# A change to a kernel

A Trainium2 kernel in Tile for eight cores. Each change is traced through the code before it is run; then its result is given, and at the end why.

## The inputs

From the reference program:

~~~python
kernel_name = 'mk_xattn_ffn_d1_seqx_r8_a23d23'
~~~

The reference program's inputs, by name, type and shape, before any split over the cores:

~~~text
x: bfloat16 [32, 64, 128]
ctx_1024: bfloat16 [32, 64, 128]
fside_BxSx3_0: bfloat16 [32, 64, 3]
L0_xattn_Wq: bfloat16 [128, 128]
L0_xattn_bq: bfloat16 [128]
L0_xattn_Wk: bfloat16 [128, 128]
L0_xattn_bk: bfloat16 [128]
L0_xattn_Wv: bfloat16 [128, 128]
L0_xattn_bv: bfloat16 [128]
L0_xattn_Wo: bfloat16 [128, 128]
L0_xattn_bo: bfloat16 [128]
L0_xattn_dist_emb: bfloat16 [33, 16]
L0_ffn_gate_wi: bfloat16 [128, 512]
L0_ffn_gate_bi: bfloat16 [512]
L0_ffn_gate_wo: bfloat16 [512, 128]
L0_ffn_gate_bo: bfloat16 [128]
L0_ffn_exp_wi: bfloat16 [8, 128, 512]
L0_ffn_exp_bi: bfloat16 [8, 512]
L0_ffn_exp_wo: bfloat16 [8, 512, 128]
L0_ffn_exp_bo: bfloat16 [8, 128]
~~~

## The kernel

This version passes the check below.

~~~python
import contextlib
import math
import ml_dtypes
import numpy as np
from concourse import bass, mybir
BF = mybir.dt.bfloat16
F16 = mybir.dt.float16
F32 = mybir.dt.float32
I32 = mybir.dt.int32
ACTF = mybir.ActivationFunctionType
ALU = mybir.AluOpType
AX = mybir.AxisListType
ET = mybir.EngineType
SELU_L = 1.0507009873554805
SELU_A = 1.6732632423543772
NB = 4
L = 64
D = 128
H = 16
HD = 8
E = 8
F = 512
FC = 4
NTOK = NB * L
C = 32
ISQ = 1.0 / math.sqrt(HD)
def input_shard_spec():
    ax = ("core_a", "core_b", "hbm")
    return {
        "x": (ax, None, None),
        "ctx_1024": (ax, None, None),
        "fside_BxSx3_0": (ax, None, None),
    }
def _consts():
    p = np.arange(128)
    thr = ((p % 32) + 1.0) ** 2 * (25.0 / 1024.0)
    h8 = (p[:, None] // HD) % 8 == np.arange(8)[None, :]
    mks = p[:, None] // 32 == np.arange(4)[None, :]
    iota = np.broadcast_to(np.arange(1, C + 1) - 512.0, (128, C))
    return np.concatenate(
        [thr[:, None], -(thr * (1 - 2.0 ** -21))[:, None], mks, h8, iota], axis=1
    ).astype(np.float32)
def bc(ap, axis, n):
    v = ap.unsqueeze(axis)
    shape = list(v.shape)
    shape[axis] = n
    return v.to_broadcast(shape)
def kernel(tc, ins, outs):
    nc = tc.nc
    out = outs[0]
    x, ctx, fs = ins["x"], ins["ctx_1024"], ins["fside_BxSx3_0"]
    de = ins["L0_xattn_dist_emb"]
    colf_d = nc.inline_tensor(_consts(), name="c_colf")
    DVE, ACT, PE, POOL = nc.vector, nc.scalar, nc.tensor, nc.gpsimd
    with (
        tc.sbuf_pool(name="c", bufs=1) as cp,
        tc.sbuf_pool(name="w", bufs=3) as wp,
        tc.psum_pool(name="ps", bufs=4) as pp,
        tc.manual_schedule(),
    ):
        def ct_(shape, dt, name):
            return cp.tile(shape, dt, name=name)
        def bank(name, pool=pp, tag="s"):
            return pool.tile([128, 512], F32, name=name, tag=tag)
        pq = ct_([128, 2, L, 3], BF, "pq")
        pk = ct_([128, 2, 3], BF, "pk")
        xt = ct_([128, 2, D], BF, "xt")
        xp = ct_([128, 2, D], BF, "xp")
        ct = ct_([128, 2, D], BF, "ct")
        colf = ct_([128, 14 + C], F32, "colf")
        Wq, Wk, Wv, Wo = [ct_([D, D], BF, n) for n in ("Wq", "Wk", "Wv", "Wo")]
        emb = ct_([128, 2 * H], BF, "emb")
        bz = ct_([128, 9, D], BF, "bz")
        brow = bz[:, 0:4, :]
        gbo, gbi, ebi, ebo, e0 = [bz[:, 4 + i, :] for i in range(5)]
        gwi = ct_([D, F], BF, "gwi")
        gwo = ct_([D, FC, D], BF, "gwo")
        ewi = ct_([D, E, F], BF, "ewi")
        ewo = ct_([D, E, FC, D], BF, "ewo")
        z = ct_([128, 512], BF, "z")
        DVE.memset(z[:], 0.0)
        DVE.memset(bz[:].rearrange("p a b -> p (a b)"), 0.0)
        DVE.memset(e0[0:1], 1.0)
        e0c = bc(e0, 1, 2)
        bkd = ct_([128, 2, 2, 64], BF, "bkd")
        DVE.memset(bkd[:].rearrange("p a b c -> p (a b c)"), 0.0)
        def pairv(ap):
            return ap[:, :, :].rearrange("b s d -> (b s) d").rearrange("(a p) d -> p a d", p=128)
        fsf = fs[:, :, :].rearrange("b k c -> (b k c)")
        sld, gld = nc.sync.dma_start, nc.gpsimd.dma_start
        n3 = L * 3
        fsb = fsf.rearrange("(a b f) -> b a f", b=2, f=n3)
        pqv = [pq[64 * hb:64 * hb + 64].rearrange("p a k c -> p a (k c)") for hb in range(2)]
        sld(out=pqv[0], in_=bc(fsb[0], 0, 64))
        sld(out=pk[:], in_=fsf.rearrange("(a p c) -> p a c", p=128, c=3))
        sld(out=xt[:], in_=pairv(x))
        sld(out=ct[:], in_=pairv(ctx))
        sld(out=Wk[:], in_=ins["L0_xattn_Wk"][:, :])
        sld(out=Wv[:], in_=ins["L0_xattn_Wv"][:, :])
        sld(out=colf[:], in_=colf_d[:, :])
        sld(out=Wq[:], in_=ins["L0_xattn_Wq"][:, :])
        sld(out=brow[0:1, 0, :], in_=ins["L0_xattn_bq"][:].unsqueeze(0))
        sld(out=Wo[:], in_=ins["L0_xattn_Wo"][:, :])
        sld(out=gwi[:], in_=ins["L0_ffn_gate_wi"][:, :])
        sld(out=gwo[:], in_=ins["L0_ffn_gate_wo"][:, :].rearrange("(c p) h -> p c h", c=FC))
        sld(out=brow[0:1, 3, :], in_=ins["L0_xattn_bo"][:].unsqueeze(0))
        bvb = ct_([128, 1], BF, "bvb")
        bvr = ct_([128, 128], BF, "bvr")
        sld(out=bvb[:], in_=ins["L0_xattn_bv"][:].rearrange("(p o) -> p o", o=1))
        sld(out=gbi[0:FC], in_=ins["L0_ffn_gate_bi"][:].rearrange("(c p) -> c p", c=FC))
        sld(out=gbo[0:1], in_=ins["L0_ffn_gate_bo"][:].unsqueeze(0))
        sld(out=ebi[0:E * FC], in_=ins["L0_ffn_exp_bi"][:, :].rearrange("e (c p) -> (e c) p", c=FC))
        sld(out=ebo[0:E], in_=ins["L0_ffn_exp_bo"][:, :])
        sld(out=xp[:].rearrange("p a d -> p (a d)"), in_=x[:, :, :].rearrange("b s d -> (b s d)").rearrange("(p f) -> p f", p=128))
        for g in range(2):
            e2 = slice(4 * g, 4 * g + 4)
            sld(out=ewi[:, e2, :], in_=ins["L0_ffn_exp_wi"][e2, :, :].rearrange("e h f -> h e f"))
            sld(out=ewo[:, e2], in_=ins["L0_ffn_exp_wo"][e2, :, :].rearrange("e (c p) h -> p e c h", c=FC))
        lna = ct_([128, 1], F32, "lna")
        DVE.memset(lna[:], math.log(SELU_A))
        dummy = ct_([1, 1], F32, "dummy")
        ACT.activation(out=dummy[:], in_=lna[0:1, :], func=ACTF.Exp)
        mhalf = ct_([128, 2], F32, "mhalf")
        DVE.memset(mhalf[:], -0.5)
        vm = ct_([128, NB, 8, 18], F16, "vm")
        QB = ct_([128, 2, 2, 128], F16, "QB")
        DVE.memset(vm[:].rearrange("p a b c -> p (a b c)"), 0.0)
        DVE.memset(QB[:].rearrange("p a b c -> p (a b c)"), 0.0)
        for c in range(2):
            DVE.memset(vm[64 * c:64 * c + 64, :, :, 16 + c], 1.0)
        def heat(tile, n, w=512):
            for _ in range(n):
                PE.matmul(tile[:, 0:w], lhsT=z[:, 0:128], rhs=z[:, 0:w], start=True, stop=True, skip_group_check=True)
        one = ct_([128, 128], BF, "one")
        gld(out=pqv[1], in_=bc(fsb[1], 0, 64))
        POOL.memset(one[:], 1.0)
        id2 = ct_([128, 64], F16, "id2")
        POOL.affine_select(out=id2[:], in_=one[:, 0:64], pattern=[[-1, 64]], compare_op=ALU.is_equal, fill=0.0, base=0, channel_multiplier=1)
        POOL.affine_select(out=id2[:], in_=id2[:], pattern=[[-1, 64]], compare_op=ALU.not_equal, fill=1.0, base=-64, channel_multiplier=1)
        sel_w = ct_([128, L, 32], F16, "sel_w")
        ACT.copy(out=sel_w[:, 32:64], in_=bc(id2[:, 32:64], 2, 32))
        DVE.tensor_copy(out=sel_w[:, 0:32], in_=bc(id2[:, 0:32], 2, 32))
        ident = ct_([128, 128], BF, "ident")
        POOL.affine_select(out=ident[:], in_=one[:], pattern=[[-1, 128]], compare_op=ALU.is_equal, fill=0.0, base=0, channel_multiplier=1)
        gld(out=bkd[0:1], in_=bc(ins["L0_xattn_bk"][:].rearrange("(h f) -> h f", h=2).unsqueeze(0), 2, 2))
        gld(out=emb[:], in_=bass.AP(de[:, :].tensor, 0, [[0, 4], [H, 32], [1, 2 * H]]))
        id16 = ct_([128, 128], F16, "id16")
        POOL.tensor_copy(out=id16[:], in_=ident[:])
        def mm(o, lhsT, rhs, start=False, stop=True):
            PE.matmul(o, lhsT=lhsT, rhs=rhs, start=start, stop=stop, skip_group_check=True)
        warm = bank("warm")
        heat(warm, 8)
        dif = [ct_([128, 3, L], F32, "dif%d" % a) for a in range(2)]
        sq = [ct_([128, 3, L], F32, "sq%d" % a) for a in range(2)]
        for a in range(2):
            DVE.tensor_tensor(out=dif[a][:].rearrange("p c k -> p k c"), in0=pq[:, a], in1=bc(pk[:, a], 1, L), op=ALU.subtract)
            ACT.activation(out=sq[a][:], in_=dif[a][:], func=ACTF.Square)
        mv1 = ct_([128, 2, 2], F32, "mv1")
        rs1 = ct_([128, 2], F32, "rs1")
        st = [wp.tile([128, 6], F32, name="st") for _ in range(2)]
        ve1 = ct_([128, 2], F32, "ve1")
        s2 = [ct_([128, L], F32, "s2%d" % a) for a in range(2)]
        hl = [ct_([128, 2, L], F16, "hl%d" % a) for a in range(2)]
        hs = [ct_([128, L], F16, "hs%d" % a) for a in range(2)]
        def dsum(a, c):
            (DVE, POOL)[a].tensor_tensor(out=s2[a][:], in0=(s2[a][:] if c == 2 else sq[a][:, 0, :]), in1=sq[a][:, c, :], op=ALU.add)
        def dhi(a):
            DVE.tensor_scalar(out=hs[a][64:128], in0=s2[a][64:128], scalar1=30.0, scalar2=None, op0=ALU.min)
            DVE.tensor_scalar(out=hl[a][0:64, 0, :], in0=s2[a][0:64], scalar1=30.0, scalar2=None, op0=ALU.min)
        def dlo(a):
            DVE.scalar_tensor_tensor(out=hl[a][64:128, 1, :], in0=s2[a][64:128], scalar=30.0, in1=hs[a][64:128], op0=ALU.min, op1=ALU.subtract)
            DVE.scalar_tensor_tensor(out=hl[a][64:128, 0, :], in0=s2[a][0:64], scalar=30.0, in1=hl[a][0:64, 0, :], op0=ALU.min, op1=ALU.subtract)
        for i in range(2):
            DVE.bn_stats(out=st[i][:], in_=xt[:, i, :])
        dsum(1, 1)
        dsum(1, 2)
        dsum(0, 1)
        for i in range(2):
            DVE.bn_aggr(out=mv1[:, i, :], in_=st[i][:])
        dsum(0, 2)
        DVE.tensor_scalar(out=ve1[:], in0=mv1[:, :, 1], scalar1=1e-5, scalar2=None, op0=ALU.add)
        POOL.tensor_tensor(out=rs1[:], in0=ve1[:], in1=mhalf[:], op=ALU.pow)
        dhi(0)
        dlo(0)
        dhi(1)
        dlo(1)
        tp = pp.tile([128, 2, 128], BF, name="tp", tag="s")
        for i in range(2):
            PE.transpose(tp[:, i, :], ct[:, i, :], ident[:])
        ctT = ct_([128, NTOK], BF, "ctT")
        ACT.copy(out=ctT[:], in_=tp[:].rearrange("p a b -> p (a b)"))
        psk = bank("psk")
        pskv = psk[:, 0:256].rearrange("p (h n) -> p h n", h=2)
        ctv = ctT[:].rearrange("p (a b k) -> p b a k", a=2, b=2)
        for hh in range(2):
            mm(pskv[:, hh], bkd[:, hh].rearrange("p b f -> p (b f)"), e0, start=(hh == 0))
        for hb in range(2):
            for hh in range(2):
                mm(pskv[64 * hb:64 * hb + 64, hh], Wk[:, 64 * hh:64 * hh + 64], ctv[:, hb])
        kTs = ct_([128, 2, 2, L], F16, "kTs")
        pb_stack = contextlib.ExitStack()
        pb = pb_stack.enter_context(tc.psum_pool(name="pb", bufs=1))
        ACT.copy(out=hl[0][0:64, 1, :], in_=hs[0][64:128])
        ACT.copy(out=kTs[:], in_=psk[:, 0:256].rearrange("p (h a k) -> p h a k", h=2, a=2))
        KM = ct_([128, 8, 2, 2, L], F16, "KM")
        def kmask(eng, h):
            eng.tensor_scalar(out=KM[:, h].rearrange("p a b k -> p (a b k)"), in0=kTs[:].rearrange("p a b k -> p (a b k)"), scalar1=colf[:, 6 + h:7 + h], scalar2=None, op0=ALU.mult)
        embd = ct_([128, H], F32, "embd")
        POOL.tensor_tensor(out=embd[:], in0=emb[:, H:2 * H], in1=emb[:, 0:H], op=ALU.subtract)
        ebD = ct_([128, 4, H], F16, "ebD")
        POOL.tensor_tensor(out=ebD[:], in0=bc(embd[:], 1, 4), in1=bc(colf[:, 2:6], 2, H), op=ALU.mult)
        ebA = ct_([128, 4, H], F16, "ebA")
        sel_tiles = {}
        def sel(st):
            pr, jq = st // 4, st % 4
            ps = pp.tile([128, 4, 128], F32, name="selp", tag="s")
            for jj in range(4):
                j = 4 * jq + jj
                mm(ps[:, jj, :], sel_w[:, 4 * j:4 * j + 4, :].rearrange("p a b -> p (a b)"), hl[pr][:].rearrange("p a b -> p (a b)"), start=True)
            sel_tiles[st] = ps
        oh_tiles = {}
        def step(st, act):
            oh = wp.tile([128, 4, 128], BF, name="oh", bufs=5)
            ps = sel_tiles[st]
            if act:
                ACT.activation(out=oh[:], in_=ps[:], func=ACTF.Sign, bias=colf[:, 1:2])
                oh_tiles[st] = (oh, ebA)
            else:
                DVE.tensor_scalar(out=oh[:], in0=ps[:], scalar1=colf[:, 0:1], scalar2=-0.5, op0=ALU.is_ge, op1=ALU.add)
                oh_tiles[st] = (oh, ebD)
        oT = ct_([128, 2, 128], F16, "oT")
        P = [wp.tile([128, H, L], F16, name="P") for _ in range(2)]
        pT = [wp.tile([128, 8, 128], F16, name="pT") for _ in range(2)]
        with pb_stack:
            psv = pb.tile([128, NB, D], F32, name="psv", tag="S11")
            S = [[pb.tile([128, L, 8], F32, name="S%d%d" % (a, b), tag="S%d%d" % (a, b)) for b in range(2)] for a in range(2)]
            def bias(st):
                pr, jq = st // 4, st % 4
                oh, eb = oh_tiles[st]
                for jj in range(4):
                    j = 4 * jq + jj
                    for hh in range(2):
                        mm(S[pr][hh][:, 4 * j:4 * j + 4, :].rearrange("p k h -> p (k h)"), oh[:, jj, :], eb[:, :, 8 * hh:8 * hh + 8], start=(j == 0), stop=False)
            def scores(pr):
                for hh in range(2):
                    mm(S[pr][hh][:].rearrange("p k h -> p (k h)"), QB[:, hh, pr, :], KM[:, :, hh, pr, :].rearrange("p h k -> p k h"), stop=False)
            nm = {}
            def rowmax(pr, q):
                t = wp.tile([128, 8], BF, name="nm", bufs=4)
                DVE.tensor_reduce(out=t[:], in_=S[pr][q][:].rearrange("p k h -> p h k"), axis=AX.X, op=ALU.max, negate=True)
                nm[pr, q] = t
            def submax(pr, q):
                mm(S[pr][q][:].rearrange("p k h -> p (k h)"), ident[:], bc(nm[pr, q][:], 1, L))
            def expo(pr, q):
                hs_ = slice(8 * q, 8 * q + 8)
                ACT.activation(out=P[pr][:, hs_, :], in_=S[pr][q][:].rearrange("p k h -> p h k"), func=ACTF.Exp)
            def ptrans(pr, q, n):
                b = bank("pt")
                heat(b, n)
                pt = b[:].bitcast(F16)[:, 0:512].rearrange("p (a b) -> p a b", b=128)
                for hp in range(4):
                    h0 = 8 * q + 2 * hp
                    PE.transpose(pt[:, hp, :], P[pr][:, h0:h0 + 2, :].rearrange("p a b -> p (a b)"), id16[:])
                return pt
            def pevac(pr, q, pt, eng):
                eng(out=pT[pr][:, 4 * q:4 * q + 4, :], in_=pt)
            def pvmm(pr, q, po):
                v = po[:, 0:144].rearrange("p (a c) -> p a c", c=18)
                for hp in range(4 * q, 4 * q + 4):
                    for hb in range(2):
                        mm(v[64 * hb:64 * hb + 64, hp, :], pT[pr][:, hp, 64 * hb:64 * hb + 64], vm[:, 2 * pr + hb, hp, :], start=(hp == 0))
            sel(0)
            step(0, True)
            xn = ct_([128, 2, D], F16, "xn")
            for i in range(2):
                DVE.tensor_scalar(out=xn[:, i, :], in0=xt[:, i, :], scalar1=mv1[:, i, 0:1], scalar2=rs1[:, i:i + 1], op0=ALU.subtract, op1=ALU.mult)
            DVE.tensor_scalar(out=ebA[:], in0=ebD[:], scalar1=0.5, scalar2=None, op0=ALU.mult)
            sel(1)
            step(1, False)
            for b in range(NB):
                for c in range(2):
                    mm(psv[64 * c:64 * c + 64, b, :], ctT[:, L * b:L * b + L], Wv[:], start=(b == 0))
            tp = pp.tile([128, 2, 128], F16, name="tp", tag="s")
            for i in range(2):
                PE.transpose(tp[:, i, :], xn[:, i, :], id16[:])
            xnT = ct_([128, NTOK], F16, "xnT")
            ACT.copy(out=xnT[:], in_=tp[:].rearrange("p a b -> p (a b)"))
            ACT.copy(out=hl[1][0:64, 1, :], in_=hs[1][64:128])
            for h in range(2, 6):
                kmask(DVE, h)
            def vcopy(c):
                ACT.copy(
                    out=vm[64 * c:64 * c + 64, :, :, 8 * c:8 * c + 8],
                    in_=psv[64 * c:64 * c + 64].rearrange("p b (hp two d) -> p b hp two d", two=2, d=8)[:, :, :, c, :])
            for h in range(2):
                kmask(POOL, h)
            POOL.tensor_copy(out=bvr[:], in_=bc(bvb[:, 0], 1, 128))
            sel(2)
            step(2, True)
            bias(0)
            psq = bank("psq")
            mm(psq[:, 0:256], Wq[:], xnT[:], start=True)
            mm(psq[:, 0:256], brow[:, 0, :], e0c)
            for h in range(6, 8):
                kmask(DVE, h)
            for hb in range(2):
                for hh in range(2):
                    ACT.activation(
                        out=QB[64 * hb:64 * hb + 64, hh, :, 64 * hb:64 * hb + 64],
                        in_=psq[64 * hh:64 * hh + 64, 0:256].rearrange("p (a b k) -> p b a k", a=2, b=2)[:, hb],
                        func=ACTF.Copy, scale=ISQ)
            vcopy(0)
            vcopy(1)
            sel(3)
            step(3, False)
            bias(1)
            sel(4)
            step(4, True)
            bias(2)
            sel(5)
            step(5, False)
            scores(0)
            sel(6)
            step(6, True)
            bias(3)
            sel(7)
            step(7, True)
            rowmax(0, 0)
            rowmax(0, 1)
            bias(4)
            scores(1)
            bias(5)
            bias(6)
            bias(7)
            submax(0, 0)
            submax(0, 1)
            rowmax(1, 0)
            rowmax(1, 1)
            expo(0, 0)
            expo(0, 1)
            b0 = bank("pt")
            heat(b0, 1)
            submax(1, 0)
            pt0 = ptrans(0, 0, 0)
            submax(1, 1)
            pevac(0, 0, pt0, DVE.tensor_copy)
            expo(1, 0)
            expo(1, 1)
            pt1 = ptrans(0, 1, 0)
            pevac(0, 1, pt1, DVE.tensor_copy)
            pt2 = ptrans(1, 0, 0)
            po0 = bank("po")
            pvmm(0, 0, po0)
            pevac(1, 0, pt2, DVE.tensor_copy)
            pt3 = ptrans(1, 1, 0)
            pvmm(0, 1, po0)
        def attn_rc(v):
            rc = wp.tile([128, 8, 2], F32, name="rc")
            DVE.reciprocal(out=rc[:], in_=v[:, :, 16:18])
            return rc
        def attn_on(v, rc):
            on = wp.tile([128, H, HD], F16, name="on")
            DVE.tensor_tensor(out=on[:].rearrange("p (a c) d -> p a c d", c=2), in0=v[:, :, 0:16].rearrange("p a (c d) -> p a c d", c=2), in1=bc(rc[:], 3, HD), op=ALU.mult)
            return on
        def attn_out(pr, on):
            pst = pp.tile([128, 128], F16, name="pst", tag="s")
            PE.transpose(pst[:], on[:].rearrange("p a b -> p (a b)"), id16[:])
            ACT.copy(out=oT[:, pr, :], in_=pst[:])
        def oproj_pre(pr, n, pool):
            pw = bank("pw", pool, "w")
            heat(pw, n)
            mm(pw[:, 0:128], e0, brow[:, 3, :], start=True)
            mm(pw[:, 0:128], bvr[:], Wo[:])
            mm(pw[:, 0:128], ident[:], xt[:, pr, :])
            return pw
        mv2 = ct_([128, 2, 2], F32, "mv2")
        rs2 = ct_([128, 2], F32, "rs2")
        xc = ct_([128, 2, D], F16, "xc")
        yn = ct_([128, 2, D], F16, "yn")
        ynT = ct_([128, 2, 128], F16, "ynT")
        bos = ct_([128, D], BF, "bos")
        bos8 = ct_([128, D], BF, "bos8")
        wvg = gwi[:].rearrange("p (c f) -> p f c", c=FC)
        def ln2_bn(pr, pw):
            st_ = wp.tile([128, 6], F32, name="st")
            DVE.bn_stats(out=st_[:], in_=pw[:, 0:128])
            return st_
        def ln2_pow(pr):
            ve = wp.tile([128, 1], F32, name="ve")
            DVE.tensor_scalar(out=ve[:], in0=mv2[:, pr, 1:2], scalar1=1e-5, scalar2=None, op0=ALU.add)
            POOL.tensor_tensor(out=rs2[:, pr:pr + 1], in0=ve[:], in1=mhalf[:, 0:1], op=ALU.pow)
        def ln2_center(pr, pw):
            DVE.tensor_scalar(out=xc[:, pr, :], in0=pw[:, 0:128], scalar1=mv2[:, pr, 0:1], scalar2=None, op0=ALU.subtract)
        def ln2_diag(pr):
            dg = wp.tile([128, 128], F16, name="dg")
            DVE.tensor_scalar(out=dg[:], in0=id16[:], scalar1=rs2[:, pr:pr + 1], scalar2=None, op0=ALU.mult)
            return dg
        def ln2_T(pr, dg, n):
            pst = bank("pyn")
            heat(pst, n)
            mm(pst[:, 0:128], xc[:, pr, :], dg[:], start=True)
            ACT.copy(out=ynT[:, pr, :], in_=pst[:, 0:128])
        def ln2_yn(pr):
            POOL.tensor_scalar(out=yn[:, pr, :], in0=xc[:, pr, :], scalar1=rs2[:, pr:pr + 1], scalar2=None, op0=ALU.mult)
        pc = tc.psum_pool(name="pc", bufs=2)
        with pc as pc:
            def gate_pre(pr, n, pool=pc, tag="h"):
                ph = [bank("ph", pool, tag) for _ in range(2)]
                heat(ph[0], n)
                for a in range(2):
                    mm(ph[a][:, 0:256], gbi, bc(ident[:, 2 * a:2 * a + 2], 2, 128), start=True)
                return ph
            def gate_mm(pr, ph):
                for c in range(FC):
                    mm(ph[c // 2][:, 128 * (c % 2):128 * (c % 2) + 128], wvg[:, :, c], ynT[:, pr, :])
            def gate_exp(pr, ph, a):
                ex = wp.tile([128, 256], F16, name="ex2", bufs=4)
                ACT.activation(out=ex[:], in_=ph[a][:, 0:256], func=ACTF.Exp, bias=lna[:])
                return ex
            def gate_relu(pr, ph, a):
                rl = wp.tile([128, 256], F16, name="rl2", bufs=4)
                DVE.tensor_scalar(out=rl[:], in0=ph[a][:, 0:256], scalar1=0.0, scalar2=None, op0=ALU.max)
                return rl
            def gate_em(ex):
                em = wp.tile([128, 256], F16, name="em2", bufs=4)
                DVE.tensor_scalar(out=em[:], in0=ex[:], scalar1=SELU_A, scalar2=-SELU_A, op0=ALU.min, op1=ALU.add)
                return em
            def gate_out(pr, rl, em, n):
                pg = bank("pg")
                heat(pg, n)
                mm(pg[:, 0:128], e0, bos[:], start=True)
                for src, c in [(rl, 2), (rl, 3), (rl, 0), (rl, 1), (em, 0), (em, 1), (em, 2), (em, 3)]:
                    mm(pg[:, 0:128], src[c // 2][:, 128 * (c % 2):128 * (c % 2) + 128], gwo[:, c, :])
                return pg
            POOL.tensor_scalar(out=bos[:], in0=gbo, scalar1=1.0 / SELU_L, scalar2=None, op0=ALU.mult)
            POOL.tensor_scalar(out=bos8[:], in0=ebo, scalar1=1.0 / SELU_L, scalar2=None, op0=ALU.mult)
            v0 = po0[:, 0:144].rearrange("p (a c) -> p a c", c=18)
            DVE.tensor_copy(out=pT[1][:, 4:8, :], in_=pt3)
            rc0 = attn_rc(v0)
            on0 = attn_on(v0, rc0)
            po1 = bank("po")
            pvmm(1, 0, po1)
            pw0 = oproj_pre(0, 0, pc)
            pvmm(1, 1, po1)
            pw1 = oproj_pre(1, 0, pc)
            attn_out(0, on0)
            ph0 = gate_pre(0, 1)
            v1 = po1[:, 0:144].rearrange("p (a c) -> p a c", c=18)
            rc1 = attn_rc(v1)
            on1 = attn_on(v1, rc1)
            mm(pw0[:, 0:128], oT[:, 0, :], Wo[:])
            attn_out(1, on1)
            ph1 = gate_pre(1, 1, pp, "s")
            bn0 = ln2_bn(0, pw0)
            DVE.bn_aggr(out=mv2[:, 0, :], in_=bn0[:])
            ln2_pow(0)
            ln2_center(0, pw0)
            mm(pw1[:, 0:128], oT[:, 1, :], Wo[:])
            bn1 = ln2_bn(1, pw1)
            DVE.bn_aggr(out=mv2[:, 1, :], in_=bn1[:])
            dg0 = ln2_diag(0)
            ln2_pow(1)
            ln2_center(1, pw1)
            ln2_T(0, dg0, 2)
            pe = [bank("pe", pc, "w") for _ in range(2)]
            def pev(g):
                return pe[g][:].rearrange("p (e c s) -> p e c s", e=4, c=FC)
            def pe_bias(g):
                mm(pe[g][:], ebi, bc(ident[:, 16 * g:16 * g + 16], 2, C), start=True)
            gate_mm(0, ph0)
            dg1 = ln2_diag(1)
            ex0a = gate_exp(0, ph0, 0)
            rl0b = gate_relu(0, ph0, 1)
            ln2_T(1, dg1, 0)
            pe_bias(0)
            ex0b = gate_exp(0, ph0, 1)
            rl0a = gate_relu(0, ph0, 0)
            gate_mm(1, ph1)
            pe_bias(1)
            ln2_yn(0)
            ln2_yn(1)
            em0a = gate_em(ex0a)
            ex1a = gate_exp(1, ph1, 0)
            rl1b = gate_relu(1, ph1, 1)
            em0 = (em0a, gate_em(ex0b))
            pg0 = gate_out(0, (rl0a, rl0b), em0, 0)
            ex1b = gate_exp(1, ph1, 1)
            rl1a = gate_relu(1, ph1, 0)
            em1 = (gate_em(ex1a), gate_em(ex1b))
            pg1 = gate_out(1, (rl1a, rl1b), em1, 0)
            mk = ct_([128, 2, E], F16, "mk")
            pos = ct_([128, 2, E], F32, "pos")
            cnt = ct_([1, 1], I32, "cnt")
            Pm = ct_([128, 2, E, C], F16, "Pm")
            PmW = ct_([128, 2, E, C], BF, "PmW")
            we = ct_([128, 2, E], F32, "we")
            m8 = ct_([128, 2, 8], F32, "m8")
            den = ct_([128, 2], F32, "den")
            lg = ct_([128, 2, E], F32, "lg")
            rden = ct_([128, 2], F32, "rden")
            idE = ct_([128, E, C], BF, "idE")
            tri = ct_([128, 128], F16, "tri")
            POOL.affine_select(out=tri[:], in_=one[:], pattern=[[1, 128]], compare_op=ALU.is_ge, fill=0.0, base=0, channel_multiplier=-1)
            POOL.affine_select(out=tri[:], in_=tri[:], pattern=[[1, 128]], compare_op=ALU.not_equal, fill=-511.0, base=0, channel_multiplier=-1)
            POOL.tensor_copy(out=idE[:], in_=bc(ident[:, 0:E], 2, C))
            def route_mask(i, pg):
                DVE.max(out=m8[:, i, :], in_=pg[:, 0:128])
                DVE.tensor_scalar(out=mk[:, i, :], in0=pg[:, 0:E], scalar1=m8[:, i, 1:2], scalar2=None, op0=ALU.is_ge)
            def route_pos(i):
                ppos = bank("ppos")
                mm(ppos[:, 0:E], tri[:], mk[:, i, :], start=True)
                if i == 1:
                    mm(ppos[:, 0:E], one[:], mk[:, 0, :])
                return ppos
            def route_slots(i, ppos):
                DVE.tensor_tensor(out=Pm[:, i], in0=bc(colf[:, 14:14 + C], 1, E), in1=bc(ppos[:, 0:E], 2, C), op=ALU.is_equal)
            def route_w(i, pg):
                DVE.tensor_tensor(out=den[:, i:i + 1], in0=m8[:, i, 0:1], in1=m8[:, i, 1:2], op=ALU.add)
                DVE.reciprocal(out=rden[:, i:i + 1], in_=den[:, i:i + 1])
                DVE.tensor_scalar(out=we[:, i, :], in0=lg[:, i, :], scalar1=rden[:, i:i + 1], scalar2=SELU_L, op0=ALU.mult, op1=ALU.mult)
                POOL.tensor_tensor(out=PmW[:, i], in0=Pm[:, i], in1=bc(we[:, i, :], 2, C), op=ALU.mult)
            route_mask(0, pg0)
            ppos0 = route_pos(0)
            route_mask(1, pg1)
            for i, pg in enumerate((pg0, pg1)):
                ACT.copy(out=lg[:, i, :], in_=pg[:, 0:E])
            ppos1 = route_pos(1)
            pcnt = bank("pcnt")
            for i in range(2):
                mm(pcnt[:, 0:E], one[:], mk[:, i, :], start=(i == 0))
            route_slots(0, ppos0)
            py = []
            oTp = oT[:].rearrange("p a t -> p (a t)").rearrange("p (t two) -> p two t", two=2)
            for i in range(2):
                t = bank("py", pc, "h")
                mm(t[:, 0:128], e0, brow[:, 3, :], start=True)
                mm(t[:, 0:128], bvr[:], Wo[:])
                mm(t[:, 0:128], ident[:], xp[:, i, :])
                mm(t[:, 0:128], oTp[:, i, :], Wo[:])
                py.append(t)
            pxg = [bank("pxg") for _ in range(2)]
            for g in range(2):
                mm(pxg[g][:, 0:128], yn[:, 0, :], Pm[:, 0, 4 * g:4 * g + 4, :].rearrange("p e s -> p (e s)"), start=True)
            route_slots(1, ppos1)
            DVE.tensor_reduce(out=cnt[:], in_=pcnt[0:1, 0:E], axis=AX.X, op=ALU.max)
            for g in range(2):
                mm(pxg[g][:, 0:128], yn[:, 1, :], Pm[:, 1, 4 * g:4 * g + 4, :].rearrange("p e s -> p (e s)"))
            xg = ct_([128, 2, 4, C], F16, "xg")
            ACT.copy(out=pos[:, 0, :], in_=ppos0[:, 0:E])
            ACT.copy(out=pos[:, 1, :], in_=ppos1[:, 0:E])
            DVE.tensor_copy(out=xg[:, 0].rearrange("p a b -> p (a b)"), in_=pxg[0][:, 0:128])
            ACT.copy(out=xg[:, 1].rearrange("p a b -> p (a b)"), in_=pxg[1][:, 0:128])
            route_w(0, pg0)
            route_w(1, pg1)
            pog = [bank("pog") for _ in range(2)]
            def pog_start(g):
                heat(pog[g], 1)
                mm(pog[g][:, 0:128], idE[:, 4 * g:4 * g + 4, :].rearrange("p a b -> p (a b)"), bos8[:], start=True)
            pog_start(0)
            for g in range(2):
                for e4 in range(4):
                    e = 4 * g + e4
                    wv = ewi[:, e, :].rearrange("p (c f) -> p f c", c=FC)
                    for c in range(FC):
                        mm(pev(g)[:, e4, c, :], wv[:, :, c], xg[:, g, e4, :])
            pog_start(1)
            def ffn2(g, h, last):
                hv = h[:].rearrange("p (e c s) -> p e c s", e=4, c=FC)
                for e4 in range(4):
                    e = 4 * g + e4
                    for c in range(FC):
                        mm(pog[g][32 * e4:32 * e4 + 32, 0:128], hv[:, e4, c, :], ewo[:, e, c, :])
            ex, em, rl = [[wp.tile([128, 512], F16, name=n + "e", bufs=2) for _ in range(2)] for n in ("ex", "em", "rl")]
            ACT.activation(out=ex[0][:], in_=pe[0][:], func=ACTF.Exp, bias=lna[:])
            DVE.tensor_scalar(out=rl[1][:], in0=pe[1][:], scalar1=0.0, scalar2=None, op0=ALU.max)
            ACT.activation(out=rl[0][:], in_=pe[0][:], func=ACTF.Relu)
            ACT.activation(out=ex[1][:], in_=pe[1][:], func=ACTF.Exp, bias=lna[:])
            over = nc.values_load(cnt[0:1, 0:1], min_val=0, max_val=NTOK, skip_runtime_bounds_check_because="a count of at most 256 tokens, used in one comparison only")
            DVE.tensor_scalar(out=em[0][:], in0=ex[0][:], scalar1=SELU_A, scalar2=-SELU_A, op0=ALU.min, op1=ALU.add)
            DVE.tensor_scalar(out=em[1][:], in0=ex[1][:], scalar1=SELU_A, scalar2=-SELU_A, op0=ALU.min, op1=ALU.add)
            pmt = pp.tile([128, 2, 2, 128], BF, name="pmt", tag="s")
            for i in range(2):
                for g in range(2):
                    PE.transpose(pmt[:, g, i, :], PmW[:, i, 4 * g:4 * g + 4, :].rearrange("p e s -> p (e s)"), ident[:])
            PmT = ct_([128, 2, NTOK], BF, "PmT")
            ACT.copy(out=PmT[:], in_=pmt[:].rearrange("p g i t -> p g (i t)"))
            og = ct_([128, 2, D], F16, "og")
            ffn2(1, rl[1], False)
            ffn2(0, rl[0], False)
            ffn2(0, em[0], True)
            ffn2(1, em[1], True)
            DVE.tensor_copy(out=og[:, 0, :], in_=pog[0][:, 0:128])
            ACT.copy(out=og[:, 1, :], in_=pog[1][:, 0:128])
            PmT2, og2 = ct_([128, 2, NTOK], BF, "PmT2"), ct_([128, 2, D], F16, "og2")
            with tc.If(over > C):
                with tc.For_i(C, over, C):
                    DVE.tensor_scalar(out=pos[:], in0=pos[:], scalar1=-float(C), scalar2=None, op0=ALU.add)
                    DVE.tensor_tensor(
                        out=Pm[:], in0=bc(bc(colf[:, 14:14 + C], 1, E), 1, 2), in1=bc(pos[:], 3, C), op=ALU.is_equal)
                    DVE.tensor_tensor(out=PmW[:], in0=Pm[:], in1=bc(we[:], 3, C), op=ALU.mult)
                    for g in range(2):
                        for i in range(2):
                            mm(pe[g][:, 0:128], yn[:, i, :], Pm[:, i, 4 * g:4 * g + 4, :].rearrange("p e s -> p (e s)"), start=(i == 0))
                        DVE.tensor_copy(out=xg[:, g].rearrange("p a b -> p (a b)"), in_=pe[g][:, 0:128])
                    for i in range(2):
                        for g in range(2):
                            PE.transpose(pmt[:, g, i, :], PmW[:, i, 4 * g:4 * g + 4, :].rearrange("p e s -> p (e s)"), ident[:])
                    DVE.tensor_copy(out=PmT2[:], in_=pmt[:].rearrange("p g i t -> p g (i t)"))
                    for g in range(2):
                        mm(pe[g][:], ebi, bc(ident[:, 16 * g:16 * g + 16], 2, C), start=True)
                        for e4 in range(4):
                            e = 4 * g + e4
                            wv = ewi[:, e, :].rearrange("p (c f) -> p c f", c=FC)
                            for c in range(FC):
                                mm(pev(g)[:, e4, c, :], wv[:, c, :], xg[:, g, e4, :])
                        ACT.activation(out=ex[g][:], in_=pe[g][:], func=ACTF.Exp, bias=lna[:])
                        DVE.tensor_scalar(out=em[g][:], in0=ex[g][:], scalar1=SELU_A, scalar2=-SELU_A, op0=ALU.min, op1=ALU.add)
                        DVE.scalar_tensor_tensor(out=rl[g][:], in0=pe[g][:], scalar=0.0, in1=em[g][:], op0=ALU.max, op1=ALU.add)
                        mm(pog[g][:, 0:128], idE[:, 4 * g:4 * g + 4, :].rearrange("p a b -> p (a b)"), bos8[:], start=True)
                        ffn2(g, rl[g], True)
                        DVE.tensor_copy(out=og2[:, g, :], in_=pog[g][:, 0:128])
                        for i in range(2):
                            mm(py[i][:, 0:128], PmT2[:, g, :].rearrange("p (t two) -> p two t", two=2)[:, i, :], og2[:, g, :])
            for g in range(2):
                for i in range(2):
                    mm(py[i][:, 0:128], PmT[:, g, :].rearrange("p (t two) -> p two t", two=2)[:, i, :], og[:, g, :])
            y = ct_([128, 2 * D], BF, "y")
            DVE.tensor_copy(out=y[:, 0:D], in_=py[0][:, 0:128])
            ACT.copy(out=y[:, D:2 * D], in_=py[1][:, 0:128])
        every = ct_([128, 8, 2 * D], BF, "every")
        ov = out[:, :, :].rearrange("b s d -> (b s d)").rearrange("(r p f) -> p r f", r=8, p=128)
        parts = [slice(a, b) for a, b in ((0, 28), (28, 66), (66, 104), (104, 128))]
        with tc.collective(replica_groups=[list(range(8))], shared_outs=[every[:]], sems=len(parts)) as cc:
            for k, p in enumerate(parts):
                cc.remote_dma_broadcast_einops(every[p], y[p], remote_sem=cc.sems[k], repeat="R p f -> S p R f")
            for k, p in enumerate(parts):
                cc.wait_inc(cc.sems[k], 16, acquire=[every[p]])
                nc.sync.dma_start(out=ov[p], in_=every[p])
~~~

## The check

Each version is built for the chip and then run in the instruction-level simulator with its race detector on. The run must end, and the outputs must be finite and agree with the reference within bounds. A version can fail by a data race, a semaphore race, a deadlock, NaN or inf, wrong values, a read of memory that it has not written, or a refusal by the build. The simulator fills memory that was never written with NaN and refuses most reads of bytes that still belong to an earlier tile. Tile gives a tile its slot at its first write; tiles of one tag take their slots in the order in which the code first writes them, while other ready work may be reordered; a deadlock over slots is found when the kernel is built. The race detector takes semaphore waits and drains, with what follows from them, as order. Queue order serves between TensorE's matmuls and transposes, except in the row-tile case below; on another engine it does not order a compute instruction's write after an earlier compute instruction's read, whatever the distance. It also counts as data races, when nothing orders them, two engines on one PSUM bank and 32-partition quadrant, reads included; two matmuls from different row tiles of one tiling mode into one bank and quadrant; and two Pool instructions in which different Q7 cores both read or both write the same 16 partitions, the cores being counted from each operand's start partition. A wait on an engine's compute instruction covers its earlier compute instructions. Most reads of SBUF or PSUM bytes last written under another tensor's name are refused, padding included.

## Change 1, to the kernel above

~~~diff
--- before.py
+++ after.py
@@ -497,7 +497,6 @@
             m8 = ct_([128, 2, 8], F32, "m8")
             den = ct_([128, 2], F32, "den")
             lg = ct_([128, 2, E], F32, "lg")
-            rden = ct_([128, 2], F32, "rden")
             idE = ct_([128, E, C], BF, "idE")
             tri = ct_([128, 128], F16, "tri")
             POOL.affine_select(out=tri[:], in_=one[:], pattern=[[1, 128]], compare_op=ALU.is_ge, fill=0.0, base=0, channel_multiplier=-1)
@@ -514,17 +513,14 @@
                 return ppos
             def route_slots(i, ppos):
                 DVE.tensor_tensor(out=Pm[:, i], in0=bc(colf[:, 14:14 + C], 1, E), in1=bc(ppos[:, 0:E], 2, C), op=ALU.is_equal)
-            def route_w(i, pg):
-                DVE.tensor_tensor(out=den[:, i:i + 1], in0=m8[:, i, 0:1], in1=m8[:, i, 1:2], op=ALU.add)
-                DVE.reciprocal(out=rden[:, i:i + 1], in_=den[:, i:i + 1])
-                DVE.tensor_scalar(out=we[:, i, :], in0=lg[:, i, :], scalar1=rden[:, i:i + 1], scalar2=SELU_L, op0=ALU.mult, op1=ALU.mult)
-                POOL.tensor_tensor(out=PmW[:, i], in0=Pm[:, i], in1=bc(we[:, i, :], 2, C), op=ALU.mult)
             route_mask(0, pg0)
             ppos0 = route_pos(0)
             route_mask(1, pg1)
             for i, pg in enumerate((pg0, pg1)):
-                ACT.copy(out=lg[:, i, :], in_=pg[:, 0:E])
+                ACT.activation(out=lg[:, i, :], in_=pg[:, 0:E], func=ACTF.Copy, scale=SELU_L)
             ppos1 = route_pos(1)
+            POOL.tensor_tensor(out=den[:], in0=m8[:, :, 0], in1=m8[:, :, 1], op=ALU.add)
+            POOL.tensor_tensor(out=we[:], in0=lg[:], in1=bc(den[:], 2, E), op=ALU.divide)
             pcnt = bank("pcnt")
             for i in range(2):
                 mm(pcnt[:, 0:E], one[:], mk[:, i, :], start=(i == 0))
@@ -550,8 +546,8 @@
             ACT.copy(out=pos[:, 1, :], in_=ppos1[:, 0:E])
             DVE.tensor_copy(out=xg[:, 0].rearrange("p a b -> p (a b)"), in_=pxg[0][:, 0:128])
             ACT.copy(out=xg[:, 1].rearrange("p a b -> p (a b)"), in_=pxg[1][:, 0:128])
-            route_w(0, pg0)
-            route_w(1, pg1)
+            for i in range(2):
+                POOL.tensor_tensor(out=PmW[:, i], in0=Pm[:, i], in1=bc(we[:, i, :], 2, C), op=ALU.mult)
             pog = [bank("pog") for _ in range(2)]
             def pog_start(g):
                 heat(pog[g], 1)
~~~

### Trace

1. Hunks in order.
 - Hunk 1 drops the tile `rden` ([128, 2] F32, pool "c").
 - Hunk 2a deletes `route_w`: per half, two DVE ops into `den` and `rden`, one DVE op into `we`, one POOL op into `PmW`.
 - Hunk 2b turns the copy of `pg[:, 0:E]` into `lg` into an ACT Copy with `scale=SELU_L`.
 - Hunk 2c adds two POOL ops after `route_pos(1)`: `den` from `m8`, then `we` as `lg` divided by `den`.
 - Hunk 3 replaces the two `route_w` calls with two POOL multiplies into `PmW[:, i]`.
 - No PSUM tile, tag or hand-written semaphore is added.

2. Does any deleted name survive? `rden` was used only inside `route_w`, and `route_w` was called only in the two removed lines. The parameter `pg` was never read in its body, so its removal does not move a last reader of `pg0` or `pg1`. No stale name remains.

3. Arithmetic. Before: `we = lg * (1/den) * SELU_L` with raw logits. Now `lg` holds SELU_L·logit, and `we = lg/den`. For logits 3 and 1, den = 4: the old weight is 3·0.25·1.0507 = 0.788, and the new one is 3.152/4 = 0.788. Is the scaled `lg` read elsewhere as a raw logit? The only reader is the new divide; the mask reads `pg[:, 0:E]` and `m8`, both unscaled. Factor counted once.

4. The ACT operand: F32 PSUM in, F32 SBUF out, immediate scale. The Trainium skill's ScalarE page gives `func(scale * in + bias)`, and `QB` already uses Copy with `scale=ISQ`. It touches the same banks at the same place as the old copy, so the bank conflicts to be ordered are the same ones.

5. Shapes. `m8[:, :, 0]` is [128, 2] with step 8, and `m8[:, :, 1]` likewise; `den[:]` is [128, 2]. `bc(den[:], 2, E)` makes [128, 2, 8] with step 0 last, matching `lg[:]` and `we[:]`. In `we[p, i, e]`, the denominator is `den[p, i]`, the same token half. For i = 0 and i = 1 the indices agree.

6. Engine legality. All new POOL operands are SBUF: `m8`, `den`, `lg`, `we`, `Pm`, `PmW`. No PSUM operand reaches POOL, which the Trainium skill's PSUM page forbids. Is `ALU.divide` accepted by a POOL tensor_tensor? The kernel runs `ALU.pow` there on F32; the Trainium skill does not say for divide. This remains a residual risk rather than a finding.

7. Who writes before the reads? `m8[:, 0]` and `m8[:, 1]` come from `DVE.max` in `route_mask(0, pg0)` and `route_mask(1, pg1)`, both traced before the POOL add. Both halves of `lg` come from the ACT loop, also before. `den` is fully written, two columns, before the divide. `Pm[:, 0]` and `Pm[:, 1]` come from `route_slots`, written before the multiplies. Every byte has its writer under its own name.

8. Ordering. DVE to POOL, ACT to POOL and POOL to POOL read-after-write edges are tracked tile accesses, and Tile generates their waits; nothing is in a critical section. All POOL operands start at partition 0, so each Q7 core keeps its own 16 partitions, and the different-core race rule does not bite.

9. Can POOL's earlier wait close a cycle? POOL's order is now `idE` copy, add, divide, multiply 0, multiply 1. The divide waits on ACT's `lg`, which waits on `pg0` and `pg1`; these need `gate_out`, whose POOL inputs (`bos`, `rs2`) precede it on the queue. The multiplies wait on DVE `route_slots`, which needs `ppos0` and `ppos1`. The "s" slots run pg0, pg1, ppos0, ppos1, then `pcnt`, which takes pg0's slot after max, is_ge and the ACT copy; none waits on the new POOL work. No cycle.

10. The overflow loop reads `bc(we[:], 3, C)` on DVE and rewrites `PmW`. `we` is written once by POOL beforehand and covers both halves; the first-pass transposes read `PmW` before the loop's write, with tracked dependencies. The weights there equal those of step 3. This closes too.

11. Weighing: no fault is established. The riskiest access is the POOL divide reading `lg` and `den`; its data are closed by the `func=ACTF.Copy, scale=SELU_L` line and the `den` add just above it. Only acceptance of divide on POOL stays unproven. The forecast is a pass.

Verdict before the run: it passes the check (chance of passing: 83 in 100).

### Result

The version was refused by the build.

~~~text
AssertionError: tensor_tensor on nc.gpsimd: divide with in0 dt.float32, in1 dt.float32 and out dt.float32 has no Pool-engine datapath: with a floating-point out the Pool engine runs only pow, or add, subtract and mult on floating-point inputs (neuron-cc: NCC_IBIR766 "the Pool engine only supports pow/add/subtract/mult for float TensorTensor", or NCC_IXCG966 / NCC_IXCG083 when in0 is a 32- or 64-bit integer); use nc.vector.tensor_tensor
~~~

## Trying a fix

The build refuses `POOL.tensor_tensor(out=we[:], in0=lg[:], in1=bc(den[:], 2, E), op=ALU.divide)`: `in0`, `in1` and `out` are all float32, and with a floating-point out the Pool engine runs only pow, add, subtract and mult. Change 1 set this off when it replaced the reciprocal and multiply of `route_w` by one divide; step 6 of the trace left the question open. The other new Pool operations are an add and multiplies on floating-point inputs, so no second divide needs mending. A repair can supply 1/`den` elsewhere and multiply on Pool. `DVE.reciprocal`, already used for this value, can invert both columns in place. Pow with exponent -1 would need another constant tile and a defined result where the sum of two logits is negative.

~~~diff
--- before.py
+++ after.py
@@ -521,5 +521,6 @@
             ppos1 = route_pos(1)
             POOL.tensor_tensor(out=den[:], in0=m8[:, :, 0], in1=m8[:, :, 1], op=ALU.add)
-            POOL.tensor_tensor(out=we[:], in0=lg[:], in1=bc(den[:], 2, E), op=ALU.divide)
+            DVE.reciprocal(out=den[:], in_=den[:])
+            POOL.tensor_tensor(out=we[:], in0=lg[:], in1=bc(den[:], 2, E), op=ALU.mult)
             pcnt = bank("pcnt")
             for i in range(2):
~~~

Every Pool operation left in the route is an add or a multiply, and the reciprocal is the one that the passing kernel ran. Tile orders the Pool add, the DVE reciprocal and the Pool multiply through `den`. DVE now waits for Pool before `route_slots(0, ppos0)`, but Pool's earlier work needs nothing later on DVE, so no cycle closes. The weight is SELU_L times logit over `den`, as before up to rounding. What remains is a second fault hidden by the refusal. Chance of passing: 91 in 100.

The patched version passed the check.

The run confirms that the build accepts the version and that its outputs agree with the reference; it was not run on a chip. The patch cures the fault. It gives up the single Pool divide and keeps the merged add, weight and multiplies on Pool. `DVE` now waits for Pool's add before `route_slots(0, ppos0)`. Adding `den` on `DVE` as well would avoid that wait.

## Why change 1 failed

The rule comes from the message: with a floating-point output, Pool's tensor_tensor offers pow, or add, subtract and mult on floating-point inputs. Engine, operation and dtypes decide it, so no operand value or ordering matters. The kernel before the change was protected because `route_w` took its reciprocal on `DVE` and left Pool only a multiply.

On a chip. The build refuses this version, so no program exists and nothing reaches a chip.

The trace in hindsight. Step 6 asked the right question, "Is `ALU.divide` accepted by a POOL tensor_tensor?", but set the working `ALU.pow` beside it and left it as "a residual risk rather than a finding". One operation on an engine says nothing of another. Step 11 then forecast a pass with that legality unproven; its "data are closed" answers who writes the bytes, not whether the engine has the operation.

The printed code gave a warning, not proof: every Pool tensor_tensor in the passing kernel uses add, subtract, mult or pow, and the reciprocals into `rden` and `rc` run on `DVE`. A first Pool divide was thus without precedent there.

Step 7 omits that the `PmW` multiplies also need `we`, which the divide writes earlier on Pool; that changes nothing. The arithmetic of step 3 holds, and the patched version keeps it up to rounding.

To carry over. When a change moves arithmetic to a Pool tensor_tensor with floating-point output, check the operation itself: pow, or add, subtract and mult on floating-point inputs, are accepted, and divide is refused.
